# A change to a kernel

A Trainium2 kernel in raw Bass. Each change is traced through the code before it is run; then its result is given, and at the end why.

## The inputs

The reference program's inputs, by name, type and shape:

~~~text
x: float32 [16, 128, 512]
ctx_1024: float32 [16, 2048, 512]
L0_xattn_Wq: float32 [512, 512]
L0_xattn_bq: float32 [512]
L0_xattn_Wk: float32 [512, 32]
L0_xattn_bk: float32 [32]
L0_xattn_Wv: float32 [512, 32]
L0_xattn_bv: float32 [32]
L0_xattn_Wo: float32 [512, 512]
L0_xattn_bo: float32 [512]
L0_attn_Ww: float32 [512, 512]
L0_attn_Wr: float32 [512, 512]
L0_attn_decay: float32 [4]
L0_attn_log_alpha: float32 [4]
L0_ffn_Wg: float32 [512, 16]
L0_ffn_w1: float32 [16, 512, 2048]
L0_ffn_w2: float32 [16, 2048, 512]
~~~

## The kernel

This version passes the check below. Parts that the changes do not touch are left out, as marked.

~~~python
from contextlib import ExitStack
import numpy as np
import concourse.bass as bass
from concourse import mybir
F32, F32R, U32 = mybir.dt.float32, mybir.dt.float32r, mybir.dt.uint32
ALU, ACT, AX = mybir.AluOpType, mybir.ActivationFunctionType, mybir.AxisListType
P = 128
B, S, D = 16, 2048, 512
NH, HD = 16, 32
DC = D // P
KB = S // P
HG = NH // 4
DH = 4
CH = 64
E, F = 16, 2048
FT = F // P
CAP = (B * P + E - 1) // E
ROWS = E * CAP
EPS = 1e-5
# ... lines 20 to 31 stand in the diff
GROUP = 2 * KB
NORM, XN, XNT, QPROJ, QSPLIT, QTURN = 1, 3, 5, 8, 14, 18
TILE_AT = [27 + 4 * k for k in range(KB)]
KV_AT = [TILE_AT[4 * c + 3] + 3 for c in range(4)]
KVS_AT = [t + 2 for t in KV_AT]
VT_AT = [t + 4 for t in KV_AT]
POST = dict(xb=5, oT1=10, x1=13, x1_add=17, norm2=19, xn2=20, xn2T=22, x12=22, sq=21, rn=23, rk=24, V=25, V_copy=29,
            rkT=30, I=33, MT=34, XT1=36, X1=39, Vn=93, oT2=96, x2=99, x2_add=103, norm3=105, xn3=106, xn3T=108,
# ... lines 40 to 46 stand in the diff
        self.sem, self.per, self.by = sem, per, by
    def at(self, n, i=0):
        return self.sem, self.by * (n * self.per + i + 1)
class Named(Count):
    def __init__(self, sem, names):
        self.names = names.split()
        Count.__init__(self, sem, len(self.names))
    def at(self, n, name):
# ... lines 55 to 63 stand in the diff
def load_w1(e, T, dst, expert, half):
    cols = slice(half * (F // 2), (half + 1) * (F // 2))
    return e.dma_start(dst[:, :, cols], T["w1"][expert].rearrange("(c p) f -> p c f", p=P)[:, :, cols])
def attention(nc, T, w1_first, w1_in):
    with ExitStack() as ctx:
        def sb(name, shape, dt=F32):
            return ctx.enter_context(nc.sbuf_tensor(name, shape, dt))
        def count(name, per=1, by=1):
            return Count(ctx.enter_context(nc.semaphore(name)), per, by)
        def named(name, names):
            return Named(ctx.enter_context(nc.semaphore(name)), names)
        bank = [ctx.enter_context(nc.psum_tensor(f"bank{i}", [P, 512], F32)) for i in range(8)]
        A_BANK, B_BANK, PV_BANK, T_BANK, KV_BANK, P_BANK = bank[0:2], bank[2:4], bank[4], bank[5], bank[6], bank[7]
        cst = sb("cst", [P, NCONST, P])
        ident = cst[:, C_IDENT, :]
        iota = sb("iota", [P, E])
        wq, wo, ww, wr = (sb(n, [P, DC, D]) for n in ("wq", "wo", "ww", "wr"))
        wkv = sb("wkv", [P, DC, 2 * HD])
        wg = sb("wg", [P, DC, E])
        bq, bo, bkv = sb("bq", [P, D]), sb("bo", [P, D]), sb("bkv", [2 * HD, 1])
        decay, lalpha = sb("decay", [P, DH]), sb("lalpha", [P, DH])
        logg, alpha = sb("logg", [P, DH]), sb("alpha", [P, DH])
        decT, decI = (sb(n, [P, DH, P]) for n in ("decT", "decI"))
        mhalf, eps = sb("mhalf", [P, DH]), sb("eps", [P, 1])
# ... lines 88 to 104 stand in the diff
        xr, x1, xn2, x12, rk, V, Y, turned = (
            sb(n, [P, D]) for n in ("xr", "x1", "xn2", "x12", "rk", "V", "Y", "turned"))
# ... lines 107 to 109 left out
        XT, MT, X, IT, Vn = xr, x1, xn2, rk, Y
# ... lines 111 to 116 left out
        before = sb("before", [P, E])
        sc = sb("sc", [P, 12])
        sidx = sb("sidx", [P, 1], U32)
        first_in, wq_in, w_in, const_in = (count(n, 1, 16) for n in ("first_in", "wq_in", "w_in", "const_in"))
        zeroed, set_pool, set_dve = count("zeroed", 1, 16), count("set_pool"), count("set_dve")
        dec_act, dec_dve = count("dec_act"), count("dec_dve")
        FIRST, WEIGHTS, CONSTS, ZEROES = 6, 5, 5, ROWS // P + 1
        SET_POOL, SET_DVE, DEC_ACT, DEC_DVE = 6, 6, 3 + 2 * DH, 3 + 2 * DH
        x_in, ctx_in = count("x_in", 1, 16), [count(f"ctx_in{c}", 1, 16) for c in range(4)]
        xr_in, x2_out, scat_out = count("xr_in", 1, 16), count("x2_out", 1, 16), count("scat_out", 1, 16)
        mrow_in = [count(f"mrow_in{g}", 1, 16) for g in range(HG)]
        n_dve = named("norm_dve", "st mv xn")
        n_pool = named("norm_pool", "ve rs")
        xnT_pe, xnT_act, q_pe = count("xnT_pe"), count("xnT_act"), count("q_pe")
        q_dve, q_act = named("q_dve", "qf qh ql"), count("q_act")
        qT_pe, qT_act, qT_dve = count("qT_pe", 4), count("qT_act", 2), count("qT_dve", 2)
        t_pe, cxT_act = count("t_pe", KB), count("cxT_act", KB)
        kv_pe, kvlow_act, kvs_dve = count("kv_pe", 4), count("kvlow_act", 4), count("kvs_dve", 4)
        kh_pool, kh2_pool, kl_pool = count("kh_pool", 4), count("kh2_pool", 4), count("kl_pool", 4)
# ... lines 136 to 144 stand in the diff
                         "ohloc before loc valid locc row0 row d0 d1 sidx gate token token1")
        post_pool = named("post_pool", "xb ve2 rs2 x12 rn MT0 XT1 ve3 rs3")
        y_pe, z_pe, xt_pe = count("y_pe", LEVELS), count("z_pe", LEVELS), count("xt_pe", LEVELS - 1)
        y_dve, xt_dve, x_act = count("y_dve", LEVELS), count("xt_dve", LEVELS), count("x_act", LEVELS - 1)
# ... lines 149 to 153 left out
        def turn_bank(b, use):
            return [T_BANK, *B_BANK, PV_BANK][T_USES.index(use) % 4] if b == 0 else T_BANK
        def turn_read(b, use):
            n = T_USES.index(use) - (4 if b == 0 else 1)
# ... lines 158 to 160 left out
            if kind == "x":
                return xnT_act.at(b)
# ... lines 163 to 168 stand in the diff
            return t[:, h * P:(h + 1) * P]
        def banks_of(b):
            return [P_BANK] if b < LAST else [P_BANK, KV_BANK, T_BANK, PV_BANK]
# ... lines 172 to 175 left out
        def _(e):
            weight(e, wkv[:, :, 0:HD], "Wk").then_inc(first_in.sem, 16)
            weight(e, wkv[:, :, HD:2 * HD], "Wv").then_inc(first_in.sem, 16)
            for dst, src in ((ident, T["consts"][:, C_IDENT, :]), (bq[:], T["bq"]), (bkv[0:HD, :], T["bk"]),
                             (bkv[HD:2 * HD, :], T["bv"])):
# ... lines 181 to 198 left out
            for i in range(-1, B + 1):
                for t in range(TICKS):
# ... lines 201 to 219 left out
                    if t == TILE_AT[15] + 2 and i == LAST - 1:
                        e.wait_ge(*t_pe.at(LAST, KB - 1))
# ... lines 222 to 228 left out
        def _(e):
            e.wait_ge(*set_dve.at(SET_DVE - 1))
            e.wait_ge(*set_pool.at(SET_POOL - 1))
            def transposes(out, src, n=4, m=P):
                for j in range(n):
                    ins = e.transpose(out[0:m, j * P:(j + 1) * P], src(j), ident)
                return ins
            def project(out, lhs, w, c):
                return e.matmul(out[:], lhs[:, c * P:(c + 1) * P], w[:, c, :], start=c == 0, stop=c == DC - 1)
            def per_head(out, lhs, rhs, hs=range(DH)):
                for h in hs:
                    ins = e.matmul(out[:, h * P:(h + 1) * P], lhs(h), rhs(h), start=True, stop=True)
                return ins
            def largest(b, g, n):
                a = A_BANK[(17 * g + n) % 2]
# ... lines 244 to 246 left out
                    e.wait_ge(*max_dve.at(0, 64 * b + 16 * g - 1))
                elif n == 1 and 4 * b + g >= 1:
                    e.wait_ge(*mrow_act.at(0, 4 * b + g - 1))
                if n == 0:
                    e.wait_ge(*(qT_act if g % 2 else qT_dve).at(b, g // 2))
                    e.wait_ge(*kl_pool.at(b, 3))
                h, c = divmod(n, 4)
                e.matmul(a[:], qT[b % 2][0:3 * HD, (4 * g + h) * P:(4 * g + h + 1) * P],
# ... lines 255 to 261 stand in the diff
                    e.wait_ge(*mrow_in[g].at(b))
                if 64 * b + u >= 2:
                    e.wait_ge(*p_act.at(0, 64 * b + u - 2))
                e.matmul(B_BANK[u % 2][:], kT[b % 2][0:3 * HD + 1, k * P:(k + 1) * P],
# ... lines 266 to 284 stand in the diff
                    e.wait_ge(*n_dve.at(b, "xn"))
                    if b:
                        e.wait_ge(*turn_read(b, ("x", 0)))
                    transposes(turn_bank(b, ("x", 0)), lambda j: xin[:, j * P:(j + 1) * P]).then_inc(xnT_pe.sem, 1)
                if t == QPROJ:
                    if b == 0:
                        e.wait_ge(*wq_in.at(0))
                    else:
                        e.wait_ge(*kvs_dve.at(b - 1, 3))
                    e.wait_ge(*xnT_act.at(b))
                if QPROJ <= t < QPROJ + DC:
                    c = t - QPROJ
                    ins = e.matmul(KV_BANK[:], xnT[:, c, :], wq[:, c, :], start=c == 0, stop=c == DC - 1)
                    if c == DC - 1:
                        ins.then_inc(q_pe.sem, 1)
                if t - QTURN in (0, 2, 4, 6):
# ... lines 301 to 307 left out
                    transposes(turn_bank(b, ("q", g)), lambda j: q3[:, 4 * g + j, :], 4, 3 * HD).then_inc(qT_pe.sem, 1)
                if t in TILE_AT:
# ... lines 310 to 314 left out
                    transposes(turn_bank(b, ("t", k)), lambda j: cx[c][:, kk, j * P:(j + 1) * P]).then_inc(t_pe.sem, 1)
                if t in KV_AT:
                    c = KV_AT.index(t)
                    e.wait_ge(*cxT_act.at(b, 4 * c + 3))
                    e.wait_ge(*(kvs_dve.at(b, c - 1) if c else q_dve.at(b, "qf")))
                    for j in range(DC):
                        rows = slice(64 * (j % 2), 64 * (j % 2) + 2 * HD)
                        ins = e.matmul(KV_BANK[rows, :], wkv[:, j, :], cxT[c % 2][:, j, :], start=j < 2, stop=j >= 2)
                    ins.then_inc(kv_pe.sem, 1)
                if t in VT_AT:
# ... lines 325 to 335 stand in the diff
                         for i, bk in enumerate(banks)]
                if t == POST["oT1"]:
                    e.wait_ge(*o_dve.at(b, "att3"))
                    if b:
                        e.wait_ge(*post_dve.at(b - 1, "before"))
                    transposes(P_BANK, lambda h: cut(att[b % 2], h)).then_inc(post_pe.sem, 1)
                if t == POST["x1"]:
                    e.wait_ge(*post_act.at(b, "oT1"))
                if POST["x1"] <= t < POST["x1"] + DC:
                    ins = project(P_BANK, turned, wo, t - POST["x1"])
                    if t == POST["x1"] + DC - 1:
                        ins.then_inc(post_pe.sem, 1)
                if t == POST["xn2T"]:
                    e.wait_ge(*post_dve.at(b, "xn2"))
                    transposes(P_BANK, lambda h: cut(xn2, h)).then_inc(post_pe.sem, 1)
                if t == POST["V"]:
                    e.wait_ge(*post_act.at(b, "xn2T"))
                if POST["V"] <= t < POST["V"] + DC:
                    ins = project(P_BANK, turned, ww, t - POST["V"])
                    if t == POST["V"] + DC - 1:
                        ins.then_inc(post_pe.sem, 1)
                if t == POST["rkT"]:
                    e.wait_ge(*post_act.at(b, "V"))
                    e.wait_ge(*post_dve.at(b, "rk"))
                    transposes(P_BANK, lambda h: cut(rk, h)).then_inc(post_pe.sem, 1)
# ... lines 361 to 367 left out
                for lv in range(LEVELS):
# ... lines 369 to 376 left out
                    if t == LEVEL_AT[lv][2] and lv < LEVELS - 1:
                        for i, bk, hs in parts:
                            e.wait_ge(*xt_dve.at(*level(b, lv, i)))
                            for h in hs:
                                ins = e.transpose(bk[:, h * P:(h + 1) * P], cut(XT, h), ident)
                            ins.then_inc(xt_pe.sem, 1)
                if t == POST["Vn"]:
                    e.wait_ge(*xt_dve.at(*level(b, LEVELS - 1, 3)))
                    per_head(P_BANK, lambda h: cut(XT, h), lambda h: cut(V, h)).then_inc(post_pe.sem, 1)
                if t == POST["oT2"]:
                    e.wait_ge(*post_act.at(b, "Vn"))
                    per_head(P_BANK, lambda h: cut(Vn, h), lambda h: cut(IT, h)).then_inc(post_pe.sem, 1)
                if t == POST["x2"]:
                    e.wait_ge(*post_act.at(b, "oT2"))
                if POST["x2"] <= t < POST["x2"] + DC:
                    ins = project(P_BANK, turned, wr, t - POST["x2"])
                    if t == POST["x2"] + DC - 1:
                        ins.then_inc(post_pe.sem, 1)
                if t == POST["xn3T"]:
                    e.wait_ge(*post_dve.at(b, "xn3"))
                    transposes(P_BANK, lambda h: cut(xn3, h)).then_inc(post_pe.sem, 1)
                if t == POST["lg"]:
                    e.wait_ge(*post_act.at(b, "xn3T"))
                    for c in range(DC):
                        ins = e.matmul(P_BANK[:, 0:E], turned[:, c * P:(c + 1) * P], wg[:, c, :], start=c == 0,
                                       stop=c == DC - 1)
                    ins.then_inc(post_pe.sem, 1)
                if t == POST["loc"]:
                    e.wait_ge(*post_dve.at(b, "oh"))
                    e.matmul(P_BANK[:, 0:E], cst[:, C_UPPER, :], oh[:], start=True, stop=False)
                    e.matmul(P_BANK[:, 0:E], cst[:, C_ONES, :], before[:], start=False, stop=True).then_inc(
                        post_pe.sem, 1)
            for i in range(-1, B + 1):
                if i == 1:
                    e.wait_ge(*w_in.at(WEIGHTS - 1))
                    e.wait_ge(*const_in.at(CONSTS - 1))
                    e.wait_ge(*dec_dve.at(DEC_DVE - 1))
                for t in range(TICKS):
                    if 0 <= i < B and t % 2 == 0:
# ... lines 416 to 423 stand in the diff
                        if i + 1 < B and t >= 3 * GROUP:
                            largest(i + 1, 0, n)
                    if t % GROUP == MAX_TURN:
                        if 0 <= i < B and t < 3 * GROUP:
                            turn_max(i, t // GROUP + 1)
                        if i + 1 < B and t >= 3 * GROUP:
# ... lines 430 to 436 left out
        def _(e):
            weight(e, wq[:], "Wq").then_inc(wq_in.sem, 16)
            for dst, src in ((cst[:, C_UPPER:NCONST, :], T["consts"][:, C_UPPER:NCONST, :]),
                             (expo, T["consts"][:, C_EXPO:C_EXPO + 2, :]), (iota[:], T["iota"]),
                             (decay[:], T["decay"]), (lalpha[:], T["log_alpha"])):
                e.dma_start(dst, src).then_inc(const_in.sem, 16)
            e.wait_ge(*set_pool.at(SET_POOL - 1))
            def expo_of(b, u):
# ... lines 445 to 451 stand in the diff
                if 4 * b + g >= 2:
# ... lines 453 to 460 stand in the diff
                    e.copy(xnT[:].rearrange("p c t -> p (c t)"), turn_bank(b, ("x", 0))[:]).then_inc(xnT_act.sem, 1)
                if t == QSPLIT:
                    e.wait_ge(*q_dve.at(b, "qf"))
                    e.copy(q3[:].bitcast(F32R)[:, :, HD:2 * HD], qf[:].rearrange("p (h d) -> p h d", h=NH)).then_inc(
                        q_act.sem, 1)
                if t in (QTURN + 2, QTURN + 6):
                    g = (t - QTURN) // 2
                    e.wait_ge(*qT_pe.at(b, g))
                    e.copy(qT[b % 2][0:3 * HD, g * 512:(g + 1) * 512], turn_bank(b, ("q", g))[0:3 * HD, :]).then_inc(
                        qT_act.sem, 1)
                if t in TILE_AT:
                    k = TILE_AT.index(t)
                    c, kk = divmod(k, 4)
# ... lines 474 to 476 left out
                    e.copy(cxT[c % 2][:, :, kk * P:(kk + 1) * P],
                           turn_bank(b, ("t", k))[:].rearrange("p (c t) -> p c t", c=DC)).then_inc(cxT_act.sem, 1)
                if t in KVS_AT:
                    c = KVS_AT.index(t)
                    e.wait_ge(*kv_pe.at(b, c))
                    if b or c:
                        e.wait_ge(*(kvs_dve.at(b, c - 1) if c else kvs_dve.at(b - 1, 3)))
                    e.copy(kvlow[:], KV_BANK[2 * HD:4 * HD, :]).then_inc(kvlow_act.sem, 1)
                if t in VT_AT:
# ... lines 486 to 493 stand in the diff
                if t == POST["oT1"]:
                    e.wait_ge(*post_pe.at(b, "oT1"))
                    e.copy(turned[:], P_BANK[:]).then_inc(post_act.sem, 1)
                if t == POST["xn2T"]:
                    e.wait_ge(*post_pe.at(b, "xn2T"))
                    e.copy(turned[:], P_BANK[:]).then_inc(post_act.sem, 1)
                if t == POST["V_copy"]:
                    e.wait_ge(*post_pe.at(b, "V"))
                    e.copy(V[:], P_BANK[:]).then_inc(post_act.sem, 1)
                if t == POST["rkT"]:
                    e.wait_ge(*post_pe.at(b, "rkT"))
                    e.copy(rkT[:, :, 1:P + 1], heads(P_BANK[:])).then_inc(post_act.sem, 1)
                if t == POST["X1"]:
                    e.wait_ge(*post_pe.at(b, "X1"))
                    e.copy(X[:], P_BANK[:]).then_inc(post_act.sem, 1)
                for lv in range(LEVELS - 1):
                    if t == LEVEL_AT[lv][2]:
                        for i, bk in enumerate(banks):
                            w = D // len(banks)
                            e.wait_ge(*xt_pe.at(*level(b, lv, i)))
                            e.copy(X[:, i * w:(i + 1) * w], bk[:, i * w:(i + 1) * w]).then_inc(x_act.sem, 1)
                if t == POST["Vn"]:
                    e.wait_ge(*post_pe.at(b, "Vn"))
                    e.copy(Vn[:], P_BANK[:]).then_inc(post_act.sem, 1)
                if t == POST["oT2"]:
                    e.wait_ge(*post_pe.at(b, "oT2"))
                    e.copy(turned[:], P_BANK[:]).then_inc(post_act.sem, 1)
                if t == POST["xn3T"]:
                    e.wait_ge(*post_pe.at(b, "xn3T"))
                    e.copy(turned[:], P_BANK[:]).then_inc(post_act.sem, 1)
# ... lines 524 to 529 left out
            def once(t):
# ... lines 531 to 537 left out
                if t == 40:
                    e.wait_ge(*const_in.at(CONSTS - 1))
                    e.activation(logg[:], decay[:], ACT.Exp, scale=-1.0).then_inc(dec_act.sem, 1)
                    e.activation(alpha[:], lalpha[:], ACT.Exp).then_inc(dec_act.sem, 1)
# ... lines 542 to 544 left out
                if t >= 50 and t % 4 == 2 and (t - 50) // 4 < DH:
                    h = (t - 50) // 4
                    e.wait_ge(*dec_act.at(2))
                    e.activation(decT[:, h, :], expo[:, 0, :], ACT.Exp, scale=logg[:, h:h + 1]).then_inc(
                        dec_act.sem, 1)
                    e.activation(decI[:, h, :], expo[:, 1, :], ACT.Exp, scale=logg[:, h:h + 1]).then_inc(
                        dec_act.sem, 1)
            for i in range(-1, B + 1):
                for t in range(TICKS):
# ... lines 554 to 556 left out
                    if 0 <= i < B and t % 2 == 0:
                        expo_of(i, t // 2)
                    if i + 1 < B:
# ... lines 560 to 564 left out
                    if t % GROUP == MAX_ROW:
                        if 0 <= i < B and t < 3 * GROUP:
                            max_row(i, t // GROUP + 1)
                        if i + 1 < B and t >= 3 * GROUP:
                            max_row(i + 1, 0)
# ... lines 570 to 578 stand in the diff
            e.wait_ge(*set_pool.at(SET_POOL - 1))
            def aggregate(out, in_):
                e.memset(pad_dve[:], 0.0)
                return e.bn_aggr(out, in_)
            def largest(b, g, n):
                e.wait_ge(*a_pe.at(b, 17 * g + n))
                e.tensor_reduce(mpart[g % 2][:, n:n + 1], A_BANK[(17 * g + n) % 2][:], AX.X, ALU.max).then_inc(
                    max_dve.sem, 1)
                if n < 15:
                    return
# ... lines 589 to 610 stand in the diff
                    e.wait_ge(*x_in.at(b))
                    e.bn_stats(st1[:], xin[:]).then_inc(n_dve.sem, 1)
                    e.wait_ge(*n_dve.at(b, "st"))
                    aggregate(mv1[:], st1[:]).then_inc(n_dve.sem, 1)
                if t == XN:
                    e.wait_ge(*n_pool.at(b, "rs"))
                    e.tensor_scalar(xin[:], xin[:], mv1[:, 0:1], rs1[:, 1:2], ALU.subtract, ALU.mult).then_inc(
                        n_dve.sem, 1)
                if t == QSPLIT:
# ... lines 620 to 622 left out
                    e.scalar_tensor_tensor(qf[:], KV_BANK[:], SCALE, bq[:], ALU.mult, ALU.add).then_inc(q_dve.sem, 1)
# ... lines 624 to 627 left out
                    e.tensor_copy(q3[:].bitcast(F32R)[:, :, 0:HD], qf4).then_inc(q_dve.sem, 1)
                    e.wait_ge(*q_dve.at(b, "qh"))
                    e.tensor_tensor(q3[:, :, 2 * HD:3 * HD], qf4, q3[:, :, 0:HD], ALU.subtract).then_inc(q_dve.sem, 1)
                if t in (QTURN, QTURN + 4):
                    g = (t - QTURN) // 2
                    e.wait_ge(*qT_pe.at(b, g))
                    e.tensor_copy(qT[q][0:3 * HD, g * 512:(g + 1) * 512], turn_bank(b, ("q", g))[0:3 * HD, :]).then_inc(
                        qT_dve.sem, 1)
                if t in KVS_AT:
                    c = KVS_AT.index(t)
                    e.wait_ge(*kvlow_act.at(b, c))
# ... lines 639 to 645 stand in the diff
                e.wait_ge(*post_dve.at(b, "st" + tag))
                aggregate(mv[:], st[:]).then_inc(post_dve.sem, 1)
            def finish(b, t):
# ... lines 649 to 651 left out
                if t == POST["x1_add"]:
                    e.wait_ge(*post_pe.at(b, "x1"))
                    e.wait_ge(*post_pool.at(b, "xb"))
                    e.tensor_tensor(x1[:], P_BANK[:], xr[:], ALU.add).then_inc(post_dve.sem, 1)
                    e.wait_ge(*post_dve.at(b, "x1"))
                    norm_stats(x1[:], st2, mv2, b, "2")
                if t == POST["xn2"]:
                    e.wait_ge(*post_pool.at(b, "rs2"))
                    e.tensor_scalar(xn2[:], x1[:], mv2[:, 0:1], rs2[:, 1:2], ALU.subtract, ALU.mult).then_inc(
                        post_dve.sem, 1)
                if t == POST["sq"]:
                    e.wait_ge(*post_dve.at(b, "xn2"))
                    e.tensor_tensor(rk[:], xn2[:], xn2[:], ALU.mult).then_inc(post_dve.sem, 1)
                    e.wait_ge(*post_dve.at(b, "sq"))
                    e.tensor_reduce(ss[:], heads(rk[:]), AX.X, ALU.add).then_inc(post_dve.sem, 1)
                    e.wait_ge(*post_dve.at(b, "ss"))
                    e.tensor_scalar(rn[:], ss[:], 1e-24, None, ALU.max).then_inc(post_dve.sem, 1)
                if t == POST["rk"]:
                    e.wait_ge(*post_pool.at(b, "rn"))
                    e.tensor_tensor(heads(rk[:]), heads(xn2[:]), rn[:].unsqueeze(2).to_broadcast([P, DH, P]),
                                    ALU.mult).then_inc(post_dve.sem, 1)
# ... lines 673 to 755 left out
            def once(t):
# ... lines 757 to 764 left out
                if t >= 52 and t % 4 == 0 and (t - 52) // 4 < DH:
                    h = (t - 52) // 4
                    e.wait_ge(*dec_act.at(4 + 2 * h))
                    e.tensor_tensor(decT[:, h, :], decT[:, h, :], cst[:, C_UPPER, :], ALU.mult).then_inc(
                        dec_dve.sem, 1)
                    e.scalar_tensor_tensor(decI[:, h, :], decI[:, h, :], alpha[:, h:h + 1], cst[:, C_UPPER, :],
                                           ALU.mult, ALU.mult).then_inc(dec_dve.sem, 1)
# ... lines 772 to 790 left out
        def _(e):
            e.memset(route[:, 0:ROUTE - 1], 0.0).then_inc(set_pool.sem, 1)
            e.memset(route[:, ROUTE - 1:ROUTE], 1.0).then_inc(set_pool.sem, 1)
            e.memset(mhalf[:], -0.5).then_inc(set_pool.sem, 1)
            e.memset(eps[:], EPS).then_inc(set_pool.sem, 1)
# ... lines 796 to 801 stand in the diff
                e.tensor_tensor(rs[:, 1:2], rs[:, 0:1], mhalf[:, 0:1], ALU.pow).then_inc(done.sem, 1)
            def prepare(b, t):
                if t == NORM:
                    e.wait_ge(*n_dve.at(b, "mv"))
                    rsqrt(mv1, rs1, b, n_pool, "")
                if t in KVS_AT:
                    c = KVS_AT.index(t)
                    ks = slice(c * 512, (c + 1) * 512)
                    k, to = kvs[c % 2], kT[b % 2]
                    e.wait_ge(*kvs_dve.at(b, c))
                    if c == 0 and b >= 2:
                        e.wait_ge(*b_pe.at(b - 2, UNITS - 1))
                    e.tensor_copy(to[0:HD, ks], k[0:HD, :]).then_inc(kh_pool.sem, 1)
                    e.tensor_copy(to[2 * HD:3 * HD, ks], k[0:HD, :]).then_inc(kh2_pool.sem, 1)
                    e.wait_ge(*kh_pool.at(b, c))
                    e.wait_ge(*kh2_pool.at(b, c))
                    e.tensor_tensor(to[HD:2 * HD, ks], k[0:HD, :], to[0:HD, ks].bitcast(F32), ALU.subtract).then_inc(
                        kl_pool.sem, 1)
            def finish(b, t):
                if t == POST["xb"]:
                    e.wait_ge(*xr_in.at(b))
                    e.tensor_tensor(xr[:], xr[:], bo[:], ALU.add).then_inc(post_pool.sem, 1)
                if t == POST["norm2"]:
                    e.wait_ge(*post_dve.at(b, "mv2"))
                    rsqrt(mv2, rs2, b, post_pool, "2")
                if t == POST["x12"]:
                    e.wait_ge(*post_dve.at(b, "xn2"))
                    e.tensor_tensor(x12[:], x1[:], xn2[:], ALU.add).then_inc(post_pool.sem, 1)
# ... lines 830 to 832 left out
                if t == POST["rkT"]:
                    e.wait_ge(*post_pool.at(b, "x12"))
                    e.tensor_tensor(heads(MT[:])[:, :, 0:1], rkT[:, :, 0:1], rkT[:, :, 0:1], ALU.mult).then_inc(
                        post_pool.sem, 1)
                if t == POST["XT1"]:
                    e.wait_ge(*post_dve.at(b, "XT1a"))
                    e.tensor_tensor(heads(XT[:]), heads(XT[:]), ident.unsqueeze(1).to_broadcast([P, DH, P]),
                                    ALU.add).then_inc(post_pool.sem, 1)
# ... lines 841 to 843 left out
                if t == POST["loc"]:
                    e.wait_ge(*post_dve.at(b, "token"))
                    e.tensor_tensor(pad_pool[:], mhalf[:, 0:1], mhalf[:, 0:1], ALU.mult)
# ... lines 847 to 849 left out
            for i in range(-1, B + 1):
                if i == 1:
# ... lines 852 to 857 stand in the diff
                        finish(i - 1, t)
def experts(nc, T, w1_first, w1_in_first):
    with ExitStack() as ctx:
        def sb(name, shape, dt=F32):
            return ctx.enter_context(nc.sbuf_tensor(name, shape, dt))
        def count(name, per=1, by=1):
            return Count(ctx.enter_context(nc.semaphore(name)), per, by)
        bank = [ctx.enter_context(nc.psum_tensor(f"ebank{i}", [P, 512], F32)) for i in range(8)]
        T_BANK, H_BANK, Y_BANK = bank[0], bank[1:5], bank[5:7]
# ... lines 867 to 869 left out
        index = [sb(f"index{i}", [P, 1], U32) for i in range(2)]
# ... lines 871 to 877 left out
        ident = sb("eident", [P, P])
# ... lines 879 to 909 left out
        def _(e):
            e.wait_ge(*ident_in.at(0))
            def turn_rows(x):
# ... lines 913 to 916 left out
                for c in range(DC):
                    ins = e.transpose(T_BANK[:, c * P:(c + 1) * P], dis[q][:, c * P:(c + 1) * P], ident[:])
                ins.then_inc(dT_pe.sem, 1)
            def up(x, g):
# ... lines 921 to 925 left out
                for f in range(4):
                    for c in range(DC):
                        ins = e.matmul(H_BANK[g][:, f * P:(f + 1) * P],
# ... lines 929 to 931 left out
            def down(x, g):
# ... lines 933 to 938 left out
                for f in range(4):
# ... lines 940 to 942 left out
                    ins = e.matmul(Y_BANK[q][:], hl[g % 2][:, part], w2h[g][:, f, :], start=False, stop=k == FT - 1)
# ... lines 944 to 1009 left out
        def _(e):
            e.memset(pad[:], 0.0).then_inc(pad_set.sem, 1)
            e.wait_ge(*pad_set.at(0))
            for x in range(E):
                q = x % 2
                for g in range(4):
# ... lines 1016 to 1018 left out
                    e.tensor_tensor(w2l[g % 2][:, 2:4, :], w2[q][:, 4 * g + 2:4 * g + 4, :],
                                    w2h[g][:, 2:4, :].bitcast(F32), ALU.subtract).then_inc(w2l_pool.sem, 1)
# ... lines 1021 to 1024 left out
                e.tensor_tensor(pad[:, 0:1], pad[:, 1:2], pad[:, 1:2], ALU.mult).then_inc(hold_pool.sem, 1)
                e.indirect_dma_start(
                    out=T["out"].rearrange("b p d -> (b p) d"),
                    out_offset=bass.IndirectOffsetOnAxis(ap=index[q][:, 0:1], axis=0), in_=eo[q][:],
                    in_offset=None, bounds_check=B * P - 1, oob_is_err=False).then_inc(rows_out[q].sem, 16)
# ... lines 1030 to 1035 left out
def tables():
    c = np.zeros((P, NCONST + 2, P), np.float32)
    r, q = np.arange(P)[:, None], np.arange(P)[None, :]
    c[:, C_IDENT] = r == q
    same = r // CH == q // CH
    c[:, C_EXPO] = np.where(r < q, np.where(same, q - r, CH - 1 - r), 0)
    c[:, C_EXPO_I] = np.where(r < q, np.where(same, q - r, q - 1 - r), 0)
    c[:, C_UPPER] = r < q
# ... lines 1044 to 1049 stand in the diff
    return c
def kernel(**inputs):
    from concourse import bacc
    from concourse.bass_utils import run_bass_kernel_spmd
    nc = bacc.Bacc("TRN2", target_bir_lowering=False, num_devices=1)
    g = {k: np.asarray(v) for k, v in inputs.items()}
    def rows(v):
        return np.ascontiguousarray(np.broadcast_to(v[None, :], (P, v.shape[0])))
    arrays = {
        "x": g["x"], "ctx": g["ctx_1024"], "Wq": g["L0_xattn_Wq"], "Wk": g["L0_xattn_Wk"],
        "Wv": g["L0_xattn_Wv"], "Wo": g["L0_xattn_Wo"], "bq": rows(g["L0_xattn_bq"]),
        "bk": g["L0_xattn_bk"].reshape(HD, 1), "bv": g["L0_xattn_bv"].reshape(HD, 1), "bo": rows(g["L0_xattn_bo"]),
        "WwT": np.ascontiguousarray(g["L0_attn_Ww"].T), "WrT": np.ascontiguousarray(g["L0_attn_Wr"].T),
# ... lines 1063 to 1072 left out
~~~

## The check

Each version is built for the chip and then run in the instruction-level simulator with its race detector on. The run must end, and the outputs must be finite and agree with the reference within bounds. A version can fail by a data race, a semaphore race, a deadlock, NaN or inf, wrong values, a read of memory that it has not written, or a refusal by the build. The simulator fills memory that was never written with NaN and refuses most reads of bytes that still belong to an earlier tile.

## Change 1, to the kernel above

~~~diff
--- before.py
+++ after.py
@@ -20,12 +20,11 @@
 SCALE = float(HD) ** -0.5
 ROUTE = 2 * D + 2
 C_IDENT, C_UPPER, C_PAIR, C_ONES, C_DUMP, C_LEVEL = range(6)
-NCONST = C_LEVEL + 6
+C_STACK = C_LEVEL + 6
+NCONST = C_STACK + 1
 C_EXPO, C_EXPO_I = NCONST, NCONST + 1
 UNITS = HG * KB
-NP = 8
-HV = HD + 1
-OB = 64 + HV
+NP = 10
 LAST = B - 1
 LEVELS = 6
 TICKS = 2 * UNITS
@@ -40,7 +39,7 @@
             lg=111, oh=113, loc=116, store=107)
 LEVEL_AT = [[42 + 9 * n, 45 + 9 * n, 48 + 9 * n] for n in range(LEVELS)]
 MAX_AT, MAX_TURN, MAX_ROW = [1 + 5 * n // 4 for n in range(KB)], 23, 24
-PV_AT = [8 * (j // 2) + 9 for j in range(KB // 2)]
+PV_AT = [8 * j + 9 for j in range(KB // 4)]
 O_COPY, O_TURN, O_NORM = 2, 4, 5
 class Count:
     def __init__(self, sem, per=1, by=1):
@@ -55,9 +54,12 @@
         return Count.at(self, n, self.names.index(name))
 def maxima_in(t):
     return [n for n in range(KB) if MAX_AT[n] == t % GROUP]
-def pairs_in(i, t):
-    return [(b, KB * g + 2 * j) for b, at in ((i, t), (i - 1, t + TICKS)) if 0 <= b < B
-            for g in range(HG) for j in range(KB // 2) if PV_AT[j] == at - g * GROUP]
+def quad_in(i, t):
+    for b, at in ((i, t), (i - 1, t + TICKS)):
+        for g in range(HG):
+            if 0 <= b < B and at - g * GROUP in PV_AT:
+                return b, KB * g + 4 * PV_AT.index(at - g * GROUP)
+    return None
 def group_in(i, t, at):
     b, last = (i, t - GROUP) if t >= GROUP else (i - 1, t + TICKS - GROUP)
     return (b, last // GROUP) if last % GROUP == at and 0 <= b < B else None
@@ -88,17 +90,17 @@
         pad_dve, pad_pool = sb("pad_dve", [P, 1]), sb("pad_pool", [P, 1])
         cx = [w1_first[:, c, :].rearrange("p (k d) -> p k d", k=4) for c in range(4)]
         cxT = [sb(f"cxT{i}", [P, DC, 512]) for i in range(2)]
-        kvlow, kvs = sb("kvlow", [2 * HD, 512]), [sb(f"kvs{i}", [2 * HD, 512]) for i in range(2)]
-        v1 = [sb(f"v1{i}", [P, KB, HV]) for i in range(2)]
+        kvlow, kvs = sb("kvlow", [2 * HD, 512]), [sb(f"kvs{i}", [P, 512]) for i in range(2)]
+        v1 = [sb(f"v1{i}", [P, KB, HD]) for i in range(2)]
         kT = [sb(f"kT{i}", [P, S], F32R) for i in range(2)]
         qT = [sb(f"qT{i}", [P, NH * P], F32R) for i in range(2)]
         xin, xnT, qf = sb("xin", [P, D]), sb("xnT", [P, DC, P]), sb("qf", [P, D])
         q3 = sb("q3", [P, NH, 3 * HD])
         st1, mv1, rs1 = sb("st1", [P, 6]), sb("mv1", [P, 2]), sb("rs1", [P, 2])
         p = [sb(f"p{i}", [P, 512]) for i in range(NP)]
-        oS, oEven, oSum = sb("oS", [OB, 512]), sb("oEven", [P, 4, HV]), sb("oSum", [P, 4, HV])
+        oS, psum = sb("oS", [P, 512]), [sb(f"psum{i}", [P, 512]) for i in range(2)]
         mpart = [sb(f"mpart{i}", [P, 16]) for i in range(2)]
-        mneg = sb("mneg", [P, 4])
+        mneg = sb("mneg", [P, P])
         mrow = [sb(f"mrow{i}", [4, P], F32R) for i in range(2)]
         rsum = sb("rsum", [P, 4])
         att = [sb(f"att{i}", [P, D]) for i in range(2)]
@@ -136,9 +138,9 @@
         vT_pe, v_act = count("vT_pe", 4), count("v_act", 4)
         a_pe, max_dve, mneg_dve, mrow_act = (
             count("a_pe", 17 * HG), count("max_dve", UNITS), count("mneg_dve", HG), count("mrow_act", HG))
-        b_pe, p_act, pv_pe = count("b_pe", UNITS), count("p_act", UNITS), count("pv_pe", UNITS // 2)
-        oS_act, oT_pe = count("oS_act", HG), count("oT_pe", HG)
-        o_dve = named("o_dve", " ".join(f"oEven{g} oSum{g} rsum{g} att{g}" for g in range(HG)))
+        b_pe, p_act, pv_pe = count("b_pe", UNITS), count("p_act", UNITS), count("pv_pe", UNITS // 4)
+        psum_pool, oS_act, oT_pe = count("psum_pool", HG * (KB - 1)), count("oS_act", HG), count("oT_pe", HG)
+        o_dve = named("o_dve", " ".join(f"rsum{g} att{g}" for g in range(HG)))
         post_pe = named("post_pe", "oT1 x1 xn2T V rkT I X1 Vn oT2 x2 xn3T lg loc")
         post_act = named("post_act", "oT1 xn2T V rkT X1 Vn oT2 xn3T eg")
         post_dve = named("post_dve", "x1 st2 mv2 xn2 sq ss ssm rk MT IT XT1a x2 st3 mv3 xn3 lg0 lmax emax cand best oh "
@@ -163,6 +165,9 @@
             if kind == "q":
                 return qT_act.at(b, i // 2) if i % 2 else qT_dve.at(b, i // 2)
             return cxT_act.at(b, i) if kind == "t" else v_act.at(b, i)
+        def summed(n):
+            g, k = divmod(n, KB)
+            return 15 * g + max(k, 1) - 1
         def heads(ap, n=DH):
             return ap.rearrange("p (h t) -> p h t", h=n)
         def cut(t, h):
@@ -255,7 +260,7 @@
                          kT[b % 2][0:3 * HD, c * 512:(c + 1) * 512], start=True, stop=True).then_inc(a_pe.sem, 1)
             def turn_max(b, g):
                 e.wait_ge(*mneg_dve.at(b, g))
-                e.transpose(A_BANK[(17 * g + 16) % 2][0:4, 0:P], mneg[:], ident).then_inc(a_pe.sem, 1)
+                e.transpose(A_BANK[(17 * g + 16) % 2][:, 0:P], mneg[:], ident).then_inc(a_pe.sem, 1)
             def score(b, u):
                 g, k = divmod(u, KB)
                 if k == 0:
@@ -266,19 +271,23 @@
                          qT[b % 2][0:3 * HD + 1, g * 512:(g + 1) * 512], start=True, stop=True).then_inc(b_pe.sem, 1)
             def weigh(b, u):
                 g, k = divmod(u, KB)
-                e.wait_ge(*p_act.at(b, u + 1))
+                e.wait_ge(*p_act.at(b, u + 3))
                 if k == 0 and (b or g):
-                    e.wait_ge(*(o_dve.at(b, f"oSum{g - 1}") if g else o_dve.at(b - 1, f"oSum{HG - 1}")))
+                    e.wait_ge(*(o_dve.at(b, f"att{g - 1}") if g else o_dve.at(b - 1, f"att{HG - 1}")))
                 if u == 0:
                     e.wait_ge(*v_act.at(b, 3))
-                for j in (0, 1):
-                    ins = e.matmul(PV_BANK[64 * j:64 * j + HV, :], v1[b % 2][:, k + j, :], p[(u + j) % NP][:],
-                                   start=k == 0, stop=k == KB - 2)
+                for j in range(4):
+                    ins = e.matmul(PV_BANK[HD * j:HD * (j + 1), :], v1[b % 2][:, k + j, :], p[(u + j) % NP][:],
+                                   start=k == 0, stop=k == KB - 4)
                 ins.then_inc(pv_pe.sem, 1)
             def turn_out(b, g):
                 e.wait_ge(*oS_act.at(b, g))
-                for j in range(4):
-                    ins = e.transpose(PV_BANK[:, OB * j:OB * (j + 1)], oS[:, j * P:(j + 1) * P], ident[0:OB, 0:OB])
+                for h in range(4):
+                    e.matmul(PV_BANK[:, h * HD:(h + 1) * HD], cut(oS, h), cst[:, C_STACK, 0:HD], start=True, stop=True)
+                e.wait_ge(*psum_pool.at(b, 15 * g + 14))
+                for h in range(4):
+                    ins = e.matmul(PV_BANK[:, P + h:P + h + 1], cut(psum[g % 2], h), cst[:, C_ONES, 0:1], start=True,
+                                   stop=True)
                 ins.then_inc(oT_pe.sem, 1)
             def prepare(b, t):
                 if t == XNT:
@@ -325,11 +334,8 @@
                     c = VT_AT.index(t)
                     e.wait_ge(*kvs_dve.at(b, c))
                     e.wait_ge(*turn_read(b, ("v", c)))
-                    out = turn_bank(b, ("v", c))
-                    for j in range(4):
-                        ins = e.transpose(out[:, 64 * j:64 * (j + 1)], kvs[c % 2][:, j * P:(j + 1) * P],
-                                          ident[0:2 * HD, 0:2 * HD])
-                    ins.then_inc(vT_pe.sem, 1)
+                    transposes(turn_bank(b, ("v", c)), lambda j: kvs[c % 2][:, j * P:(j + 1) * P]).then_inc(
+                        vT_pe.sem, 1)
             def finish(b, t):
                 banks = banks_of(b)
                 parts = [(i, bk, range(i * DH // len(banks), (i + 1) * DH // len(banks)))
@@ -416,8 +422,9 @@
                         score(i, t // 2)
                     if i + 1 < B:
                         prepare(i + 1, t)
-                    for pair in pairs_in(i, t):
-                        weigh(*pair)
+                    quad = quad_in(i, t)
+                    if quad:
+                        weigh(*quad)
                     for n in maxima_in(t):
                         if 0 <= i < B and t < 3 * GROUP:
                             largest(i, t // GROUP + 1, n)
@@ -445,7 +452,8 @@
                 n = 64 * b + u
                 e.wait_ge(*b_pe.at(b, u))
                 if n >= NP:
-                    e.wait_ge(*pv_pe.at(0, (n - NP) // 2))
+                    e.wait_ge(*pv_pe.at(0, (n - NP) // 4))
+                    e.wait_ge(*psum_pool.at(0, summed(n - NP)))
                 e.activation(p[u % NP][:], B_BANK[u % 2][:], ACT.Exp).then_inc(p_act.sem, 1)
             def max_row(b, g):
                 e.wait_ge(*a_pe.at(b, 17 * g + 16))
@@ -453,8 +461,8 @@
                     e.wait_ge(*(mrow_in[g - 2].at(b) if g >= 2 else mrow_in[g + 2].at(b - 1)))
                 e.copy(mrow[g % 2][:], A_BANK[(17 * g + 16) % 2][0:4, 0:P]).then_inc(mrow_act.sem, 1)
             def out_sum(b, g):
-                e.wait_ge(*pv_pe.at(b, 8 * g + 7))
-                e.copy(oS[:], PV_BANK[0:OB, :]).then_inc(oS_act.sem, 1)
+                e.wait_ge(*pv_pe.at(b, 4 * g + 3))
+                e.copy(oS[:], PV_BANK[:]).then_inc(oS_act.sem, 1)
             def prepare(b, t):
                 if t == XNT:
                     e.wait_ge(*xnT_pe.at(b))
@@ -486,8 +494,8 @@
                     c = VT_AT.index(t)
                     e.wait_ge(*vT_pe.at(b, c))
                     if b >= 2 and c == 0:
-                        e.wait_ge(*pv_pe.at(b - 2, UNITS // 2 - 1))
-                    e.copy(v1[b % 2][:, 4 * c:4 * c + 4, 0:HD], turn_bank(b, ("v", c))[:, 0:4 * 2 * HD].rearrange(
+                        e.wait_ge(*pv_pe.at(b - 2, UNITS // 4 - 1))
+                    e.copy(v1[b % 2][:, 4 * c:4 * c + 4, 0:HD], turn_bank(b, ("v", c))[:].rearrange(
                         "p (k n) -> p k n", k=4)[:, :, HD:2 * HD]).then_inc(v_act.sem, 1)
             def finish(b, t):
                 banks = banks_of(b)
@@ -570,9 +578,9 @@
         @block.vector
         def _(e):
             for q in (0, 1):
-                e.memset(v1[q][:, :, HD:HV], 1.0).then_inc(set_dve.sem, 1)
                 e.memset(kT[q][3 * HD:3 * HD + 1, :].bitcast(F32), 1.0).then_inc(set_dve.sem, 1)
-            e.memset(PV_BANK[:], 0.0).then_inc(set_dve.sem, 1)
+                e.memset(kvs[q][2 * HD:P, :], 0.0).then_inc(set_dve.sem, 1)
+            e.memset(mneg[:], 0.0).then_inc(set_dve.sem, 1)
             e.wait_ge(*first_in.at(FIRST - 1))
             e.tensor_scalar(bq[:], bq[:], SCALE, None, ALU.mult).then_inc(set_dve.sem, 1)
             e.wait_ge(*set_dve.at(SET_DVE - 1))
@@ -589,22 +597,17 @@
                 if 4 * b + g:
                     e.wait_ge(*a_pe.at(0, 68 * b + 17 * g - 1))
                 e.wait_ge(*max_dve.at(b, 16 * g + 15))
-                e.tensor_reduce(mneg[:], mpart[g % 2][:].rearrange("p (h c) -> p h c", h=4), AX.X, ALU.max,
+                e.tensor_reduce(mneg[:, 0:4], mpart[g % 2][:].rearrange("p (h c) -> p h c", h=4), AX.X, ALU.max,
                                 negate=True).then_inc(mneg_dve.sem, 1)
             def out_norm(b, g):
-                halves = PV_BANK[:, 0:4 * OB].rearrange("p (h n) -> p h n", h=4)
                 e.wait_ge(*oT_pe.at(b, g))
-                e.tensor_copy(oEven[:], halves[:, :, 0:HV]).then_inc(o_dve.sem, 1)
-                e.wait_ge(*o_dve.at(b, f"oEven{g}"))
-                e.tensor_tensor(oSum[:], oEven[:], halves[:, :, 64:OB], ALU.add).then_inc(o_dve.sem, 1)
-                e.wait_ge(*o_dve.at(b, f"oSum{g}"))
-                e.reciprocal(rsum[:], oSum[:, :, HD]).then_inc(o_dve.sem, 1)
+                e.reciprocal(rsum[:], PV_BANK[:, P:P + 4]).then_inc(o_dve.sem, 1)
                 e.wait_ge(*o_dve.at(b, f"rsum{g}"))
                 if g == 0 and b >= 2:
                     e.wait_ge(*post_pe.at(b - 2, "oT1"))
                 e.tensor_tensor(att[b % 2][:, g * P:(g + 1) * P].rearrange("p (h n) -> p h n", h=4),
-                                oSum[:, :, 0:HD], rsum[:].unsqueeze(2).to_broadcast([P, 4, HD]), ALU.mult).then_inc(
-                    o_dve.sem, 1)
+                                PV_BANK[:, 0:P].rearrange("p (h n) -> p h n", h=4),
+                                rsum[:].unsqueeze(2).to_broadcast([P, 4, HD]), ALU.mult).then_inc(o_dve.sem, 1)
             def prepare(b, t):
                 q = b % 2
                 if t == NORM:
@@ -639,7 +642,7 @@
                     if b or c >= 2:
                         e.wait_ge(*(vT_pe.at(b, c - 2) if c >= 2 else vT_pe.at(b - 1, c + 2)))
                         e.wait_ge(*(kl_pool.at(b, c - 2) if c >= 2 else kl_pool.at(b - 1, c + 2)))
-                    e.scalar_tensor_tensor(kvs[c % 2][:], KV_BANK[0:2 * HD, :], bkv[:, 0:1], kvlow[:], ALU.add,
+                    e.scalar_tensor_tensor(kvs[c % 2][0:2 * HD, :], KV_BANK[0:2 * HD, :], bkv[:, 0:1], kvlow[:], ALU.add,
                                            ALU.add).then_inc(kvs_dve.sem, 1)
             def norm_stats(src, st, mv, b, tag):
                 e.bn_stats(st[:], src).then_inc(post_dve.sem, 1)
@@ -796,6 +799,20 @@
             e.memset(before[:], 0.0).then_inc(set_pool.sem, 1)
             e.memset(rkT[:, :, 0:1], 0.0).then_inc(set_pool.sem, 1)
             e.wait_ge(*set_pool.at(SET_POOL - 1))
+            def add_weights(b, u):
+                g, k = divmod(u, KB)
+                if k == 0:
+                    return
+                e.wait_ge(*p_act.at(b, u))
+                acc = psum[g % 2]
+                if k == 1:
+                    if 4 * b + g >= 2:
+                        e.wait_ge(*oT_pe.at(0, 4 * b + g - 2))
+                    first = p[(u - 1) % NP]
+                else:
+                    e.wait_ge(*psum_pool.at(b, 15 * g + k - 2))
+                    first = acc
+                e.tensor_tensor(acc[:], first[:], p[u % NP][:], ALU.add).then_inc(psum_pool.sem, 1)
             def rsqrt(mv, rs, b, done, tag):
                 e.tensor_tensor(rs[:, 0:1], mv[:, 1:2], eps[:, 0:1], ALU.add).then_inc(done.sem, 1)
                 e.wait_ge(*done.at(b, "ve" + tag))
@@ -852,6 +869,8 @@
                     e.wait_ge(*w_in.at(WEIGHTS - 1))
                     e.wait_ge(*zeroed.at(ZEROES - 1))
                 for t in range(TICKS):
+                    if 0 <= i < B and t % 2:
+                        add_weights(i, t // 2)
                     if i + 1 < B:
                         prepare(i + 1, t)
                     if i >= 1:
@@ -1044,6 +1063,7 @@
     c[:, C_PAIR] = -1.0 * ((q % 2 == 1) & (r == q - 1))
     c[:, C_ONES] = 1.0
     c[:, C_DUMP] = ROWS + r
+    c[:, C_STACK, 0:HD] = r % HD == np.arange(HD)[None, :]
     for n in range(6):
         s = 2 << n
         c[:, C_LEVEL + n] = (r // (2 * s) == q // (2 * s)) & (r % (2 * s) >= s) & (q % (2 * s) < s)
~~~

### Trace

1. Hunks in diff order.
- Constants: `C_STACK` = 12, `NCONST` = 13, `NP` 8 to 10; `HV`, `OB` go.
- `PV_AT` = [9, 17, 25, 33]; `quad_in` returns one (b, u).
- Buffers: `kvs` [128, 512], `v1` [P, 16, 32], new `psum0/1`, `oS` [P, 512], `mneg` [P, P].
- Semaphores: `pv_pe` per 16, new `psum_pool` per 60, `o_dve` named rsum/att only, `summed(n)`.
- PE: `turn_max` full width; `weigh` four matmuls into 32-row strips; `turn_out` uses `C_STACK` and `C_ONES`; V turns 128 rows; `quad_in` call.
- ACT: waits of `expo_of`, `out_sum`, `v1` copy.
- DVE: memsets, `mneg[:, 0:4]`, `out_norm` reads `PV_BANK`, `kvs` rows 0:64.
- Pool: `add_weights` at odd ticks. Host table gains the stack.

2. Constants. `cst[:, C_STACK, 0:HD]` is 1 where r % 32 equals d. The ACT-queue load `cst[:, C_UPPER:NCONST, :]` covers index 12, and the size uses the same `NCONST`. `C_EXPO` moves with it, and `tables()` has NCONST + 2 = 15 planes. The bytes exist in DRAM and are loaded.

3. `quad_in`. UNITS = 64, TICKS = 128, GROUP = 32. At i=0, t=9: at=9, g=0 gives (0, 0). At t=33: g=0 gives index 3, so (0, 12); g=1 would give 1, not in the list. At i=1, t=1: the first pair (1, 1) matches nothing; the second has at=129, g=3, difference 33, so (0, 60). Each tuple is truthy and each quad comes once; 16 per b match `pv_pe` = UNITS // 4.

4. `weigh` shapes. `v1[:, k + j, :]` is [128, 32], `p` is [128, 512], output is 32 rows at 0, 32, 64, 96. These are column tiles at quadrant starts, 512 fp32 = one bank. `start=k == 0` clears bits per bank × written quadrants, so, as the Trainium skill's PSUM page says, groups in different quadrants of one bank are independent. `stop=k == KB - 4` falls on k=12. Legal.

5. `turn_out`. `oS` [128, 128] per head against the [128, 32] stack sums the four strips: out[q, d] = sum over j of oS[32j+d, q]. Sums of `psum` against a ones column land at columns 128..131. Each matmul is a single group with start=True; clearing bits leaves data intact. The `oS_act` wait orders the overwrite of `PV_BANK`. The psum wait `15 * g + 14` is the 15th add of the group. The next `weigh` with k == 0 waits `att{g-1}`, the last DVE read of the bank. That is sound.

6. Does PE wait for the constants before `turn_out(0, 0)`? PE's printed `const_in` wait stands under `if i == 1`, while turn_out(0, 0) runs at i=0, t=36. ACT waits `const_in` in `once` at t == 40; if that runs at i=-1, the `oS_act` increment carries the order; if at i=0, out_sum at t=34 comes first and nothing does. The call of `once` is in left-out lines, so this stays undecided.

7. `mneg`: memset whole, then columns 0:4 rewritten each group; transpose output is [128, 128] in `A_BANK`, and ACT reads rows 0:4. `kvs` rows 64:128 are zeroed once and never rewritten; the transpose takes all 128 rows, and ACT reads columns 32:64 of each block. Written before read. `set_dve` increments: 2 + 2 + 1 + 1 = 6 = SET_DVE.

8. DVE `out_norm`: reciprocal of a [P, 4] PSUM slice; tensor_tensor with one PSUM input and one SBUF input, output in SBUF. One PSUM tensor input is allowed. The removed waits on oEven and oSum belong to removed buffers.

9. Pool `add_weights`. All operands are SBUF. k=1 reads p[(u-1) % 10] and p[u % 10] after p_act(u); later k read acc after psum_pool of the previous add. Reuse of `psum[g % 2]` waits `oT_pe` two groups back. `summed(n)`: n=0 gives 0, n=1 gives 0, n=15 gives 14, n=16 gives 15; each is the add that reads unit n. Correct for the unit n it names.

10. Slot reuse in `expo_of`. The write is `p[u % NP]`, with n = 64*b + u, and the guards are `pv_pe.at(0, (n - NP) // 4)` and `psum_pool.at(0, summed(n - NP))`. b=0, u=10: slot 0, previous user n=0, guard quad 0. Right. u=37: slot 7, previous user 27, guard quad 6 covers 24..27. Right. u=63: slot 3, previous user 53, guard quad 13 covers it. Right.

11. Next batch: b=1, u=0, n=64. Does n - 10 still name the slot's last user? The slot is 0 % 10 = 0. n - NP = 54 used slot 4. The last user of slot 0 is u=60 of b=0. The guard is (64-10)//4 = 13, units 52..55; the pool guard is unit 54. With NP=8, 64 was a multiple of 8 and the slots lined up; 64 % 10 = 4 breaks that.

12. When is unit 60 read by PE? Quad 15 = weigh(0, 60), issued at i=1, t=1, reading p[0], p[1], p[2], p[3]. ACT issues expo_of(1, 0) at i=1, t=0. Does another wait order them? Its `b_pe.at(1, 0)` comes from score(1, 0), which PE issues at i=1, t=0, ahead of weigh(0, 60). ACT's wait on pv_pe quad 15 is in out_sum(0, 3), at tick 2 of i=1, after the write. The other direction fails too: weigh waits `p_act.at(0, 63)`, which is before n=64's increment. So the ACT write of p[0] and the PE read of p[0] are unordered.

13. Units n=65, 66, 67 write slots 1, 2, 3, last used by 61, 62, 63. Expo for n=65 is at t=2, where out_sum's place relative to it is in unseen lines; n=64 suffices alone. The Pool read of p[0] in add_weights(0, 60) is also not covered, since the guard names unit 54.

14. Space. Growth is +4096 for `p`, +4096 for `psum`, +512 for `cst`, +496 for `mneg`, less 1056 for `oEven`/`oSum` and 128 for `v1`: 8016 bytes. The total cannot be formed from the printed lines. Deadlock: each new wait in steps 5, 9 and 10 points to an earlier tick (expo n=14 at t=28 needs quad 1 at t=17), so no cycle shows.

15. Weighing. The certain fault is the slot reuse across batches: expo_of(1, 0) overwrites `p[0]` with nothing ordering it after weigh(0, 60). The constants question would be the same class and earlier if it holds. Wrong values could follow, but the race detector should report the unordered access first. The forecast is a data race.

Verdict before the run: it fails with a data race (chance of passing: 3 in 100).

### Result

The version failed with a data race.

~~~text
RaceCondition: Single-core race (core 0)
READ(cst) without proper synchronization with prior op WRITE(cst) that updates const_in to 16, but this READ only waited on const_in >= 0. The prior op is SDMA packets on HWDGE queue of Activation (qActDynamicHW) engines 0,1,2,3,4,5,6,7,8,9,10,11,12,13,14,15 (#1 on engine 0).
Prior Instruction I-11959 : ACT DMACopy out=[dt.float32@cst_set+128:[[1536, 128], [1, 1408]]] in=[dt.float32@in_consts_set+128:[[1792, 128], [1, 1408]]] queue=qActDynamicHW mode=Copy oob_is_err=True cce_op=AluOpType.bypass single_packet=False ant_dge_precooked=True  update:S[const_in]+=16
Current Instruction I-776 :  PE Matmult wait:S[oS_act]>=1 out=[dt.float32@bank4_set:[[512, 128], [1, 32]]] in=[dt.float32@cst_set+1408:[[1536, 128], [1, 32]], dt.float32@oS_set:[[512, 128], [1, 128]]] start_tensor_calc=True stop_tensor_calc=True tile_size=(128, 128) tile_position=(0, 0) 
~~~

## Trying a fix

Step 6 left this open: PE's new read of `C_STACK` in `turn_out(0, 0)`, I-776, has only `const_in` >= 0 behind it, against the ACT-queue load I-11959. PE needs all five loads first. Steps 11 to 13's slip needs the global unit number at every `p` index.

~~~diff
--- before.py
+++ after.py
@@ -278,8 +278,10 @@
                     e.wait_ge(*v_act.at(b, 3))
                 for j in range(4):
-                    ins = e.matmul(PV_BANK[HD * j:HD * (j + 1), :], v1[b % 2][:, k + j, :], p[(u + j) % NP][:],
+                    ins = e.matmul(PV_BANK[HD * j:HD * (j + 1), :], v1[b % 2][:, k + j, :], p[(UNITS * b + u + j) % NP][:],
                                    start=k == 0, stop=k == KB - 4)
                 ins.then_inc(pv_pe.sem, 1)
             def turn_out(b, g):
+                if b == 0 and g == 0:
+                    e.wait_ge(*const_in.at(CONSTS - 1))
                 e.wait_ge(*oS_act.at(b, g))
                 for h in range(4):
@@ -455,5 +457,5 @@
                     e.wait_ge(*pv_pe.at(0, (n - NP) // 4))
                     e.wait_ge(*psum_pool.at(0, summed(n - NP)))
-                e.activation(p[u % NP][:], B_BANK[u % 2][:], ACT.Exp).then_inc(p_act.sem, 1)
+                e.activation(p[n % NP][:], B_BANK[u % 2][:], ACT.Exp).then_inc(p_act.sem, 1)
             def max_row(b, g):
                 e.wait_ge(*a_pe.at(b, 17 * g + 16))
@@ -809,9 +811,9 @@
                     if 4 * b + g >= 2:
                         e.wait_ge(*oT_pe.at(0, 4 * b + g - 2))
-                    first = p[(u - 1) % NP]
+                    first = p[(UNITS * b + u - 1) % NP]
                 else:
                     e.wait_ge(*psum_pool.at(b, 15 * g + k - 2))
                     first = acc
-                e.tensor_tensor(acc[:], first[:], p[u % NP][:], ALU.add).then_inc(psum_pool.sem, 1)
+                e.tensor_tensor(acc[:], first[:], p[(UNITS * b + u) % NP][:], ALU.add).then_inc(psum_pool.sem, 1)
             def rsqrt(mv, rs, b, done, tag):
                 e.tensor_tensor(rs[:, 0:1], mv[:, 1:2], eps[:, 0:1], ALU.add).then_inc(done.sem, 1)
~~~

The wait for `const_in` at 80 covers all five loads, which ACT issues before its loop, so it adds no cycle. With the global index, n = 64 takes slot 4, last used by unit 54, which quad 13 and the Pool guard both cover; writer and readers agree on every slot. No buffer or count changes. The remaining risk is a further fault in the new output path that the first message hid. Chance of passing: 85 in 100.

The patched version failed with a data race.

~~~text
RaceCondition: Serialization hazard (Pool instruction with Q7 core 4 writing SBUF partitions 64-79 then Pool instruction with Q7 core 0 writing SBUF partitions 64-79): the earlier instruction is Pool instruction #47 and engine Pool is only synchronized with Pool instructions through #46 when the current instruction issues; two Q7 cores both reading, or both writing, the same 16 SBUF partitions at the same time can corrupt data and hang the Pool engine (seen on trn2 hardware). Make the Pool engine wait for the earlier instruction's completion before it issues the current one.
Earlier instruction:
I-22722 :  PL TensorTensor wait:S[psum_pool]>=19 out=[dt.float32@psum1_set:[[512, 128], [1, 512]]] in=[dt.float32@psum1_set:[[512, 128], [1, 512]], dt.float32@p1_set:[[512, 128], [1, 512]]] op=AluOpType.add  update:S[psum_pool]++1
Current instruction:
[cut]
~~~

### A second try, on top of the first

The first fault is gone, and one that it hid now shows. The message, cut before the current instruction, names the add waiting `psum_pool` >= 19: increment 20, index 19 = 15 + 4, u = 21 at tick 43, writing `psum1` on 128 partitions. At tick 44 `prepare(1, 44)` runs c = 0; `to[2 * HD:3 * HD, ks]` starts at 64, so core 0 writes 64-79, as core 4 does in the add. That copy waits for `kvs_dve`, never the add. The new `add_weights` call set it off. `kl_pool`'s subtract at partition 32 makes the same clash with the add at tick 45. Pool must wait for the last add before these writes, unit t // 2 - 1, and for the subtract after them. Waits here cover all four chunks.

~~~diff
--- before.py
+++ after.py
@@ -831,4 +831,6 @@
                     if c == 0 and b >= 2:
                         e.wait_ge(*b_pe.at(b - 2, UNITS - 1))
+                    if b:
+                        e.wait_ge(*psum_pool.at(b - 1, summed(t // 2 - 1)))
                     e.tensor_copy(to[0:HD, ks], k[0:HD, :]).then_inc(kh_pool.sem, 1)
                     e.tensor_copy(to[2 * HD:3 * HD, ks], k[0:HD, :]).then_inc(kh2_pool.sem, 1)
@@ -837,4 +839,5 @@
                     e.tensor_tensor(to[HD:2 * HD, ks], k[0:HD, :], to[0:HD, ks].bitcast(F32), ALU.subtract).then_inc(
                         kl_pool.sem, 1)
+                    e.wait_ge(*kl_pool.at(b, c))
             def finish(b, t):
                 if t == POST["xb"]:
~~~

`KVS_AT` is 44, 60, 76, 92, so the units are 21, 29, 37, 45, none with k = 0, and each add is already issued by Pool. Adds count in order, so its count covers the earlier ones. The wait after the subtract, which itself follows both copies, covers the next add. Both waits name earlier Pool work, so no cycle arises. What remains is a fault later in the run, such as values or another Pool instruction in left-out lines. Chance of passing: 82 in 100.

The patched version passed the check.

The pass confirms both repairs together, not on a chip. Of the five loads `turn_out` reads only that of `cst`, but all five count in `const_in`, and only the full 80 shows that it has landed. No run tested the `p` indices or the wait after the subtract alone. It cures both faults, giving up overlap between Q7 cores around the `kT` writes. At b = 0 the wait after the subtract is more order than needed: no add runs then. The wait for the add could stand just before the copy to `to[2 * HD:3 * HD, ks]`, since the first copy starts at partition 0.

## Why change 1 failed

By the Trainium skill's DMA page, landed data is known only from the full semaphore count. Of `cst`, the old `turn_out` read only `ident`: its load is counted in `first_in`, which DVE awaits before its last `set_dve` increment, and PE awaits that. The hazard on a chip is real, but whether the load would still be in flight so late is not run.

The second fault has its own rule. In a Pool instruction the Q7 cores are counted from the operand's start partition, so an output at partition 32 or 64 puts other cores on those partitions than a full-width output does. By the skill's GPSIMD page, consecutive Pool instructions are no barrier between cores, so a wait or an explicit drain has to stand between two in which different cores write the same partitions.

The trace in hindsight. The class was reached mainly through another cause: step 15 put slot reuse first, while the first message reports the constants that step 6 left "undecided". Step 6 had the right lines and ticks, resting on the left-out call of `once`; the result settles that no `const_in` wait covers the read.

Step 2 is false in "covers index 12" and "NCONST + 2 = 15 planes": `C_LEVEL` is 5, so `C_STACK` is 11, `NCONST` 12, planes 14, as the first message's 1536 and 1792 confirm. Step 1's "`C_STACK` = 12, `NCONST` = 13" has the same slip.

Step 9 looked at memory, waits and reuse in `add_weights`, but not at which Q7 cores write which partitions beside the `kT` writes, and so missed the fault of the second run.

Steps 11 and 12 name a further real fault by the code, which no run reported: 64 % 10 = 4. The patched version lacks it, since `p[n % NP]` and `UNITS * b + u` make unit n - 10 the slot's last user.

To carry over. When a consumer starts reading another plane of a constant table, find which load and semaphore bring that plane and whether the engine has waited for it, itself or through another engine's semaphore, by its first read. When a ring's size changes, check that it divides the per-batch count if slots are indexed per batch but guarded by a global count.
